# A change to a kernel

A Trainium2 kernel in raw Bass. Each change is traced through the code before it is run; then its result is given, and at the end why.

## The inputs

From the reference program:

~~~python
kernel_name = 'mk_adaln_d1_jaxref_r4_8f7cc7'
_drawn_inputs = setup_inputs
def setup_inputs(seed: int=0):
    np.random.seed(seed)
    _w = jnp.asarray
    def _L0_attn_setup():
        import jax, jax.numpy as jnp
        import numpy as np
        import math
        DIM = 256
        H = 16
        DK = DIM // H
        SEG = 128
        NN = 2
        DIL = 4
        B, L = (2, 2048)
        def _attn(q, k, v):
            scores = jnp.einsum('bshqd,bshkd->bshqk', q, k) / math.sqrt(q.shape[-1])
            a = jax.nn.softmax(scores, axis=-1)
            return jnp.einsum('bshqk,bshkd->bshqd', a, v)
        key = jax.random.key(seed)
        ks = jax.random.split(key, 9)
        scale = 1.0 / math.sqrt(DIM)
        def lin(k):
            return jax.random.normal(k, (DIM, DIM), jnp.float32) * scale
        return {'x': jax.random.normal(ks[0], (B, L, DIM), jnp.float32), 'Wq': lin(ks[1]), 'bq': jnp.zeros((DIM,), jnp.float32), 'Wk': lin(ks[2]), 'bk': jnp.zeros((DIM,), jnp.float32), 'Wv': lin(ks[3]), 'bv': jnp.zeros((DIM,), jnp.float32), 'Wo': lin(ks[4]), 'bo': jnp.zeros((DIM,), jnp.float32)}
    _L0_attn_in = _L0_attn_setup()
    def _L0_ffn_setup():
        import jax, jax.numpy as jnp
        import numpy as np
        B, N, D, E, R, K = (4, 512, 256, 8, 64, 2)
        key = jax.random.key(seed)
        ks = jax.random.split(key, 5)
        scale = 0.02
        return {'x': jax.random.normal(ks[0], (B, N, D), dtype=jnp.float32), 'gate_w': jax.random.normal(ks[1], (D, E), dtype=jnp.float32) * scale, 'Wu': jax.random.normal(ks[2], (E, D, R), dtype=jnp.float32) * scale, 'Wv': jax.random.normal(ks[3], (E, D, R), dtype=jnp.float32) * scale, 'Wo': jax.random.normal(ks[4], (E, R, D), dtype=jnp.float32) * scale}
    _L0_ffn_in = _L0_ffn_setup()
    _L0_c = _w((lambda *s: np.random.randn(*s).astype(np.float32) * 0.05)(8, 256))
    _L0_wmod = _w((lambda *s: np.random.randn(*s).astype(np.float32) * 0.05)(256, 6 * 256) * 256 ** (-0.5))
    _d = {'L0_attn_x': _L0_attn_in['x'], 'L0_attn_Wq': _L0_attn_in['Wq'], 'L0_attn_bq': _L0_attn_in['bq'], 'L0_attn_Wk': _L0_attn_in['Wk'], 'L0_attn_bk': _L0_attn_in['bk'], 'L0_attn_Wv': _L0_attn_in['Wv'], 'L0_attn_bv': _L0_attn_in['bv'], 'L0_attn_Wo': _L0_attn_in['Wo'], 'L0_attn_bo': _L0_attn_in['bo'], 'L0_ffn_gate_w': _L0_ffn_in['gate_w'], 'L0_ffn_Wu': _L0_ffn_in['Wu'], 'L0_ffn_Wv': _L0_ffn_in['Wv'], 'L0_ffn_Wo': _L0_ffn_in['Wo'], 'L0_c': _L0_c, 'L0_wmod': _L0_wmod}
    _x0 = _d['L0_attn_x']
    _d['L0_attn_x'] = jax.random.normal(jax.random.fold_in(jax.random.key(seed), 1), (8, 2048, 256), dtype=_x0.dtype)
    del _x0
    return _d
def setup_inputs(seed=0):
    import zlib
    import numpy as np
    out = dict(_drawn_inputs(seed))
    spreads = {'L0_attn_bq': (0.0, 0.8),
     'L0_attn_bk': (0.0, 0.8),
     'L0_attn_bv': (0.0, 0.1),
     'L0_attn_bo': (0.0, 0.332)}
    factors = {'L0_ffn_gate_w': 8.0, 'L0_ffn_Wu': 8.0, 'L0_ffn_Wv': 8.0, 'L0_ffn_Wo': 8.0}
    for name, (base, spread) in spreads.items():
        noise = np.random.default_rng([zlib.crc32(name.encode()), seed]).standard_normal(out[name].shape)
        drawn = base * np.exp(spread * noise) if base else spread * noise
        out[name] = jnp.asarray(drawn.astype(out[name].dtype))
    for name, factor in factors.items():
        out[name] = (out[name] * factor).astype(out[name].dtype)
    return out
~~~

## The kernel

This version passes the check below. Parts that the changes do not touch are left out, as marked.

~~~python
from contextlib import ExitStack
import concourse.bass as bass
from concourse import mybir
ALU = mybir.AluOpType
ACT = mybir.ActivationFunctionType
AX_X = mybir.AxisListType.X
F32 = mybir.dt.float32
F32R = mybir.dt.float32r
BF16 = mybir.dt.bfloat16
U32 = mybir.dt.uint32
P = 128
DIM = 256
CH = DIM // P
HEADS = 16
DK = DIM // HEADS
HP = HEADS // CH
DIL = 4
ND = P // DIL
NG = 5
NEXP, RANK = 8, 64
# ... lines 21 to 26 left out
Q_PARTS = [0, 0, 1, 0, 2, 1]
K_PARTS = [0, 1, 0, 2, 0, 1]
VW = DK + 1
HC = 32
OW = 4 * VW + HC
RING = 4
PROBS = 4
MOD_LOADS = 3
# ... lines 35 to 43 stand in the diff
KD_CLEAR = 10
BLOCKS_CLEAR = 11
SETUP_P = 13
def view(ap, dims):
    return bass.AP(ap.tensor, ap.offset, [ap.ap[0]] + [list(d) for d in dims])
def wait(eng, sem, value):
    if not (isinstance(value, int) and value <= 0):
        eng.wait_ge(sem, value)
def wait_apart(eng, sem, value, passed):
    if not (isinstance(value, int) and value <= 0):
        eng.wait_ge(sem, value)
        eng.sem_inc(passed, 1)
def adaln_block(nc, x, wq, bq, wk, bk, wv, bv, wo, bo, gate_w, w_up, w_gate, w_down, c, wmod, out):
    batches, length, _ = x.shape
    segs = length // P
    pairs = batches * segs // 2
    seq_pairs = segs // 2
    seq_shift = seq_pairs.bit_length() - 1
    assert seq_pairs == 1 << seq_shift and pairs % RING == 0 and 2 * RING == 8
# ... lines 63 to 65 left out
    with ctx:
        def sb(name, shape, dt=F32):
            return ctx.enter_context(nc.sbuf_tensor(name, shape, dt))
        def sem(name):
            return ctx.enter_context(nc.semaphore(name))
        vseg_words = ND * HEADS * VW
        v_scr = nc.dram_tensor("v_scr", [batches * (segs + 4), ND, HEADS * VW], F32, kind="Internal").ap()
        g_scr = nc.dram_tensor("g_scr", [batches, 3 * DIM], F32, kind="Internal").ap()
# ... lines 74 to 79 left out
        bqk = sb("bqk", [P, 2, CH])
        bv_bc = sb("bv_bc", [P, DIM])
        modT = sb("modT", [P, 4 * CH * batches + 1])
        onehot = sb("onehot", [P, NG], F32)
        cT = sb("cT", [P, CH, batches])
        sT_c = sb("sT_c", [P, CH, batches])
        QS = sb("QS", [P, RING, HP, CH, 2 * P], BF16)
        KS = sb("KS", [P, RING, HP, CH, 2 * P], BF16)
        KD = sb("KD", [P, HP * CH, PLACES, ND], BF16)
        v_ring = sb("v_ring", [P, RING, 2 * HEADS * VW + 16])
# ... lines 90 to 102 left out
        x_in = sb("x_in", [P, 2, 2, DIM])
        x_res = sb("x_res", [P, 2, 2, DIM])
        gates = sb("gates", [P, 2, 3 * DIM])
# ... lines 106 to 120 left out
        xn2 = sb("xn2", [P, 2, DIM])
# ... lines 122 to 136 left out
        y32 = sb("y32", [P, 2, DIM])
        sT_hi = sb("sT_hi", [P, 2, 4, P], F32R)
        sT_lo = sb("sT_lo", [P, 2, 4, P], F32R)
        gates8 = view(o_grp[0:batches, 0, 0, 0:1], [(1, 3 * DIM)])
        bo8 = view(o_grp[0:batches, 12, 0, 0:1], [(1, DIM)])
        gtmp = view(x_res[0:batches, 0, 0, 0:1], [(2 * DIM, 2), (1, 2 * DIM)])
        stage = view(QS[:, 0, 0, 0, 0:2 * P].bitcast(F32), [(1, 8192)])
        stage_o = view(probs[:, 0, 0, 0, 0:1], [(1, 512)])
        ps_m = [ctx.enter_context(nc.psum_tensor(f"ps_m{n}", [P, 512], F32)) for n in range(2)]
        ps_s = [ctx.enter_context(nc.psum_tensor(f"ps_s{n}", [P, 512], F32)) for n in range(2)]
        ps_o = [ctx.enter_context(nc.psum_tensor(f"ps_o{n}", [P, 512], F32)) for n in range(2)]
        ps_d = [ctx.enter_context(nc.psum_tensor(f"ps_d{n}", [P, 512], F32)) for n in range(2)]
# ... lines 149 to 153 left out
        gates_out = sem("gates_out")
        pads_out = sem("pads_out")
        setup_v = sem("setup_v")
        setup_p = sem("setup_p")
        setup_a = sem("setup_a")
# ... lines 159 to 165 stand in the diff
        stored = sem("stored")
        xT_done = sem("xT_done")
        qkv_done = sem("qkv_done")
        mT_done = sem("mT_done")
        oT_done = sem("oT_done")
# ... lines 171 to 183 left out
        rs1_done = sem("rs1_done")
        h_full = sem("h_full")
        h_evac = sem("h_evac")
        h_split = sem("h_split")
        qk_evac = sem("qk_evac")
        qk_high = sem("qk_high")
        qk_split = sem("qk_split")
        v_evac = sem("v_evac")
        kd_done = sem("kd_done")
# ... lines 193 to 231 left out
        def on(pair):
            return not isinstance(pair, int) or 0 <= pair < pairs
        def done(pair):
            return min(max(pair + 1, 0), pairs) if isinstance(pair, int) else pair + 1
        def rows_of(t, pair):
            if isinstance(pair, int):
                return t[pair]
            return t[bass.ds(pair, 1)].rearrange("a p i d -> (a p) i d")
        def run_steps(eng, step):
            for p in range(-4, pairs + 2):
                step(p, p % RING)
        def seq_of(pair):
            return pair >> seq_shift
        def v_slot(pair):
            return (pair + 2 * seq_of(pair)) * 2 + 2
        @block.sync
        def _(sp):
            loads = 0
            def const_load(dst, src, loaded=const_in):
                sp.dma_start(dst, src).then_inc(loaded, 16)
                return 1
            def staged(at, n):
                return stage[:, at:at + n]
# ... lines 255 to 259 left out
            const_load(stage_mod[:, :, 0:2 * DIM], wmod_by_rows[:, :, 0:2 * DIM], mods_in)
            sp.dma_start(x_in[:, 0, :, :], rows_of(x_pairs, 0)).then_inc(x_loaded, 16)
            for n, w in enumerate((wq, wk, wv)):
                const_load(staged(512 * n, 512).rearrange("p (k n) -> p k n", k=CH),
                           w.rearrange("(k p) n -> p k n", p=P), qkv_in)
            with nc.allow_non_contiguous_dma(reason="small constants, once"):
                for n, b in enumerate((bq, bk)):
                    for k in range(CH):
                        const_load(bqk[:, n, k:k + 1],
                                   bass.AP(b.tensor, k * P, [[1, DK], [DK, HP], [1, 1]]), qkv_in)
            const_load(bv_bc[:, :], bass.AP(bv.tensor, 0, [[0, P], [1, DIM]]), qkv_in)
            sp.wait_ge(x_loaded, 16)
            sp.dma_start(x_in[:, 1, :, :], rows_of(x_pairs, 1)).then_inc(x_loaded, 16)
            for n, w in enumerate((w_up, w_gate)):
# ... lines 274 to 279 left out
            loads += const_load(stage_mod[:, :, 2 * DIM:6 * DIM], wmod_by_rows[:, :, 2 * DIM:6 * DIM])
            for j in range(HP):
                for k in range(CH):
                    row = (2 * j + k) % HP * DK
                    loads += const_load(stage_o[row:row + DK, (j // 4) * DIM:(j // 4 + 1) * DIM],
                                        wo[(k * HP + j) * DK:(k * HP + j + 1) * DK, :])
            loads += const_load(bo8[:, :], bass.AP(bo.tensor, 0, [[0, batches], [1, DIM]]))
            loads += const_load(gatew[:, :, :], gate_w.rearrange("(k p) e -> p k e", p=P))
            assert loads == CONST_LOADS
            sp.wait_ge(setup_p, BLOCKS_CLEAR)
            for e in (0, segs + 2):
                sp.dma_start(bass.AP(v_scr.tensor, e * vseg_words,
                                     [[HEADS * VW, 2 * ND], [(segs + 4) * vseg_words, batches], [1, HEADS * VW]]),
                             view(v_blk[0:2 * ND, 0, 0, 0, 0:1], [(0, batches), (1, HEADS * VW)])
                             ).then_inc(pads_out, 16)
            def maxima(pair, u, i):
                wait_apart(sp, mT_evac, 2 * pair + i + 1, settled)
                wait_apart(sp, m_in[i], 32 * pair, settled)
                for a in range(2):
                    row = STACK + a * NG
# ... lines 300 to 314 stand in the diff
                wait_apart(sp, x_loaded, 16 * p, settled)
                wait_apart(sp, xT_done, p - 1, settled)
                sp.dma_start(x_in[:, u % 2, :, :], rows_of(x_pairs, p)).then_inc(x_loaded, 16)
            def step(p, u):
                if RING <= p < pairs - RING:
# ... lines 320 to 324 left out
                if on(p - 1):
# ... lines 326 to 328 left out
                    sp.dma_start(gates[:, (u + 1) % 2, :],
                                 bass.AP(g_scr.tensor, seq_of(p - 1) * (3 * DIM), [[0, P], [1, 3 * DIM]])
# ... lines 331 to 337 left out
                    wait_apart(sp, vblk_done, 2 * p + 1, settled)
                    load_near_v(0, v_slot(p + 1))
                if on(p):
                    maxima(p, u, 1)
                a = (u + 3) % RING
# ... lines 343 to 351 stand in the diff
                    sp.dma_start(rows_of(out_pairs, p - 2), x_res[:, u % 2, :, :]).then_inc(stored, 16)
                if on(p + 3):
                    wait_apart(sp, v_out, 16 * (p + 3), settled)
                    wait_apart(sp, v_evac, p + 4, settled)
                    at = v_slot(p + 3)
                    sp.dma_start(
                        bass.AP(v_scr.tensor, at * vseg_words, [[HEADS * VW, ND], [vseg_words, 2], [1, HEADS * VW]]),
# ... lines 359 to 364 left out
            def load_near_v(i, slot):
                for half in range(2):
                    sp.dma_start(v_dil[half * 2 * ND:(half + 1) * 2 * ND, i, :],
                                 neighbours(slot + half)).then_inc(vdil_in[i], 16)
# ... lines 369 to 371 left out
            for n in range(2):
                sp.wait_ge(m_in[n], 32 * pairs)
                sp.wait_ge(stack_in[n], 96 * pairs)
        @block.tensor
        def _(pe):
            def split_mm(dst, stat, mov, first, last):
                (s_hi, s_lo), (m_hi, m_lo) = stat, mov
                nc.tensor.matmul(dst, s_hi, m_hi, start=first, stop=False)
                nc.tensor.matmul(dst, s_hi, m_lo, start=False, stop=False)
                return nc.tensor.matmul(dst, s_lo, m_hi, start=False, stop=last)
            def w(at, n):
                return w_hi[:, at:at + n], w_lo[:, at:at + n]
            mods = stage[:, 5120:8192].rearrange("p (k n) -> p k n", k=CH)
            def modulations(first):
                for n, m in ((0, 1), (1, 0)) if first else ((2, 4), (3, 3)):
                    for k in range(CH):
# ... lines 388 to 400 stand in the diff
            pe.wait_ge(setup_a, 2)
            pe.wait_ge(mods_in, 16 * MOD_LOADS)
            modulations(True)
            pe.wait_ge(setup_p, KD_CLEAR)
            def bank_left(p, last, *before):
                wait(pe, *last)
                if not 2 * RING <= p < pairs - 2 * RING:
                    for use in before:
                        wait(pe, *use)
            def x_transposed(p, u):
                pe.wait_ge(ln1_done, p + 1)
                bank_left(p, (s2_done, 2 * done(p - 5)), (qk_evac, 2 * done(p - 1)))
                for k in range(CH):
                    for i in range(2):
                        mm = nc.tensor.transpose(ps_d[0][:, (2 * k + i) * P:(2 * k + i + 1) * P],
                                                 x_in[:, u % 2, i, k * P:(k + 1) * P], ident[:, :])
                mm.then_inc(xT_done, 1)
            def down(p, i):
# ... lines 419 to 421 left out
                for e in range(4):
                    mm = split_mm(ps_d[1][:, i * DIM:(i + 1) * DIM], (sT_hi[:, i, e, :], sT_lo[:, i, e, :]),
                                  w(4096 + e * DIM, DIM), e == 0, e == 3)
                if i == 1:
                    mm.then_inc(down_done, 1)
            def maxima_transposed(p, i):
# ... lines 428 to 433 left out
                for a in range(2):
                    mm = nc.tensor.transpose(maxT[:, a * 64:(a + 1) * 64].bitcast(BF16),
                                             mparts[:, a, :, :].rearrange("p g h -> p (g h)"), identb[:, :])
                mm.then_inc(mT_done, 1)
            def experts_transposed(p, i):
# ... lines 439 to 443 left out
                for e in range(4):
                    mm = nc.tensor.transpose(ps_d[1][:, e * P:(e + 1) * P], s_act[:, i, e * P:(e + 1) * P],
                                             ident[:, :])
                mm.then_inc(sT_done, 1)
            def project(p, n):
                pe.wait_ge(h_split, p + 1)
                if p == 0 and n == 0:
                    pe.wait_ge(setup_v, QKV_READY)
                if n == 1:
                    bank_left(p, (mT_evac, 2 * done(p - 3)), (qk_evac, 2 * p + 1))
# ... lines 454 to 460 stand in the diff
                bank_left(p, (sT_split, 2 * done(p - 5)), (oT_split, done(p - 5)), (v_evac, p))
                for i in range(2):
                    for kk in range(CH):
                        mm = split_mm(ps_d[1][:, i * DIM:(i + 1) * DIM],
                                      (h_hi[:, kk, i * P:(i + 1) * P], h_lo[:, kk, i * P:(i + 1) * P]),
                                      w(1024 + kk * DIM, DIM), kk == 0, kk == CH - 1)
                mm.then_inc(qkv_done, 1)
            def o_transposed(p):
                pe.wait_ge(osum_done, 2 * p + 2)
                bank_left(p, (v_evac, done(p + 4)), (sT_split, 2 * done(p - 1)))
                for k in range(CH):
                    for i in range(2):
                        mm = nc.tensor.transpose(
                            ps_d[1][:, (2 * k + i) * P:(2 * k + i + 1) * P],
                            o_sum[:, i, k * HP:(k + 1) * HP, :].rearrange("p h c -> p (h c)"), ident[:, :])
                mm.then_inc(oT_done, 1)
            def project_out(p):
                pe.wait_ge(oT_split, p + 1)
                bank_left(p, (qk_evac, 2 * done(p + 4)), (mT_evac, 2 * done(p + 1)), (s2_done, 2 * done(p - 1)))
                for i in range(2):
                    for kk in range(CH):
                        mm = split_mm(ps_d[0][:, i * DIM:(i + 1) * DIM],
                                      (oT_hi[:, kk, i * P:(i + 1) * P], oT_lo[:, kk, i * P:(i + 1) * P]),
                                      w(1536 + kk * DIM, DIM), kk == 0, kk == CH - 1)
                mm.then_inc(attn_done, 1)
            def g_transposed(p):
                pe.wait_ge(ln2_done, p + 1)
                pe.wait_ge(mT_evac, min(2 * p + 5, 2 * pairs) if isinstance(p, int) else 2 * p + 5)
                for k in range(CH):
                    for i in range(2):
                        mm = nc.tensor.transpose(ps_d[0][:, (2 * k + i) * P:(2 * k + i + 1) * P],
                                                 xn2[:, i, k * P:(k + 1) * P], ident[:, :])
                mm.then_inc(gT_done, 1)
            def gate_logits(p):
                pe.wait_ge(g_evac, p + 1)
                for i in range(2):
                    for kk in range(CH):
                        mm = nc.tensor.matmul(lgts[:, i * NEXP:(i + 1) * NEXP], g32[:, kk, i * P:(i + 1) * P],
                                              gatew[:, kk, :], start=(kk == 0), stop=(kk == CH - 1))
                mm.then_inc(lg_done, 1)
            def experts_up(p, i, n):
# ... lines 502 to 508 left out
                for kk in range(CH):
                    mm = split_mm(ps_d[1 - n][:, :],
                                  (g_hi[:, kk, i * P:(i + 1) * P], g_lo[:, kk, i * P:(i + 1) * P]),
                                  w(2048 + 1024 * n + 512 * kk, ER), kk == 0, kk == CH - 1)
                mm.then_inc(uv_done, 1)
            def near_keys(rows, j, k, r):
# ... lines 515 to 522 stand in the diff
                    pe.wait_ge(kd_done, min(2 * p + 3, 2 * pairs) if isinstance(p, int) else 2 * p + 3)
                if t == HP:
                    pe.wait_ge(kd_done, 2 * done(p + 1))
                wait(pe, max_done, 16 * p + t - 1)
                bank = ps_m[t % 2]
                own = slice(i * P, (i + 1) * P)
                for k in range(CH):
                    q = QS[0:STACK, u, j, k, own]
                    nc.tensor.matmul(bank[:, 2 * k * P:(2 * k + 1) * P], q, KS[0:STACK, u, j, k, own],
                                     start=True, stop=True)
                    mm = nc.tensor.matmul(bank[:, (2 * k + 1) * P:(2 * k + 2) * P], q,
                                          near_keys(STACK, j, k, 2 * u + i), start=True, stop=True)
                mm.then_inc(sm_done, 1)
# ... lines 536 to 541 stand in the diff
                    pe.wait_ge(m_in[i], 32 * (p + 1))
                wait(pe, exp_done, 16 * p + t - 1)
                bank = ps_s[t % 2]
                own = slice(i * P, (i + 1) * P)
                for k in range(CH):
                    q = QS[0:ROWS, u, j, k, own]
                    nc.tensor.matmul(bank[:, 2 * k * P:(2 * k + 1) * P], KS[0:ROWS, u, j, k, own], q,
                                     start=True, stop=True)
                    mm = nc.tensor.matmul(bank[:, (2 * k + 1) * P:(2 * k + 2) * P],
                                          near_keys(ROWS, j, k, 2 * u + i), q, start=True, stop=True)
                mm.then_inc(ss_done, 1)
            def probs_times_v(p, u, t):
# ... lines 554 to 562 left out
                bank = ps_o[n % 2]
                for k in range(CH):
                    at = (2 * (t % 2) + k) * OW
                    pr = probs[:, t % PROBS, k, :, :]
                    mm = nc.tensor.matmul(bank[:, at:at + 4 * VW], pr[:, 1, :],
                                          v_blk[:, i, k * HP + j, :, :].rearrange("p g w -> p (g w)"),
                                          start=True, stop=True)
                    if n == 7:
                        mm = nc.tensor.matmul(bank[:, at + 4 * VW:at + NG * VW], pr[:, 0, :],
                                              v_own[:, u, i, k * HP + j, :], start=True, stop=True)
                if t % 2 and n < 7:
                    for h in range(4):
                        half, k = divmod(h, CH)
                        v = v_own[:, u, i, k * HP + j - 1 + half, 0:1]
                        mm = nc.tensor.matmul(bank[h * HC:(h + 1) * HC, 512 - P:512], view(v, [(1, HC)]),
                                              probs[:, (t - 1 + half) % PROBS, k, 0, :], start=True, stop=True)
                mm.then_inc(av_done, 1)
            def own_transposed(p, n):
                pe.wait_ge(own_evac, 7 * p + n + 1)
                nc.tensor.transpose(view(ps_o[n % 2][:, 4 * VW:4 * VW + 1], [(OW, 4), (1, HC)]),
                                    own_sb[:, n % 2, :], ident[:, :]).then_inc(own_back, 1)
            def step(p, u):
                for t in range(16):
                    if t in (0, 2) and on(p - 2):
# ... lines 587 to 593 stand in the diff
                    if t == 4 and on(p + 3):
                        project_v(p + 3)
                    if t == 4 and on(p):
                        maxima_transposed(p, 1)
                    if t == 5 and on(p - 1):
# ... lines 599 to 611 left out
                    if on(p + 1):
                        scores_for_max(p + 1, (u + 1) % RING, t)
# ... lines 614 to 617 left out
                    if t < 2 and on(p - 1):
                        probs_times_v(p - 1, (u + 3) % RING, t + 14)
# ... lines 620 to 629 left out
        def _(act):
            act.wait_ge(mods_in, 16 * MOD_LOADS)
            nc.scalar.activation(sT_c[:, :, :], cT[:, :, :], ACT.Tanh, scale=0.5).then_inc(setup_a, 1)
            act.wait_ge(setup_v, SILU_READY)
            nc.scalar.activation(sT_c[:, :, :], sT_c[:, :, :], ACT.Copy, scale=0.5).then_inc(setup_a, 1)
            def near_rows(near):
                nc.scalar.activation(KD[STACK:P, :, near:PLACES:4, :],
                                     view(v_ring[STACK:P, 0, 2 * HEADS * VW:2 * HEADS * VW + 1],
                                          [(0, HEADS), (0, (PLACES - near + 3) // 4), (0, ND)]),
                                     ACT.Identity, bias=onehot[STACK:P, near:near + 1]).then_inc(setup_a, 1)
            act.wait_ge(setup_p, KD_CLEAR)
            for near in range(2):
                near_rows(near)
            act.wait_ge(setup_v, MODS_READY)
            def mod(n, k, pair):
                return modT[:, bass.ds((n * CH + k) * batches + seq_of(pair), 1)]
            def modulated(p, n, full, high, full_done):
                for k in range(CH):
                    ins = nc.scalar.activation(full[:, k, :], ps_d[0][:, k * 2 * P:(k + 1) * 2 * P],
                                               ACT.Identity, scale=mod(n, k, p), bias=mod(n + 1, k, p))
                ins.then_inc(full_done, 1)
                act.wait_ge(full_done, p + 1)
                return nc.scalar.activation(high[:, :, :].rearrange("p k t -> p (k t)"),
# ... lines 653 to 659 stand in the diff
                for first in ((2 * seg + 4) % 16, (2 * seg - 1) % 16):
                    for place in range(first, PLACES, 16):
                        ins = nc.scalar.activation(KD[0:STACK, :, place, :], src, ACT.Copy)
                ins.then_inc(kd_done, 1)
            def v_blocks(p, i):
# ... lines 665 to 677 left out
            def own_copy(p, n):
                act.wait_ge(av_done, 16 * p + 2 * n + 2)
                wait(act, own_back, 7 * p + n - 1)
                nc.scalar.activation(own_sb[:, n % 2, :], ps_o[n % 2][:, 512 - P:512],
                                     ACT.Copy).then_inc(own_evac, 1)
            def max_evac(p, i):
                act.wait_ge(mT_done, 2 * p + i + 1)
                wait(act, m_in[1 - i], 32 * (p + i))
# ... lines 686 to 696 stand in the diff
                wait(act, stack_in[n], 96 * p)
                nc.scalar.activation(parts[:, n, 0, :], qk32[:, n, :, :].rearrange("p k t -> p (k t)"),
                                     ACT.Copy).then_inc(qk_high, 1)
            def s_copy(p, i):
                act.wait_ge(sT_done, 2 * p + i + 1)
# ... lines 702 to 704 left out
            def tanh_u(p, i):
                act.wait_ge(uv_done, 4 * p + 2 * i + 1)
                wait(act, s1_done, 2 * p + i)
                nc.scalar.activation(th[:, :], ps_d[1][:, :], ACT.Tanh, scale=0.5).then_inc(th_done, 1)
            def step(p, u):
                for t in range(16):
                    if t == 0 and on(p - 1):
                        own_copy(p - 1, 6)
                    if t >= 4 and t % 2 == 0 and on(p):
                        own_copy(p, (t - 4) // 2)
                    if t == 4 and on(p):
# ... lines 716 to 724 stand in the diff
                        act.wait_ge(xT_done, p + 4)
                        wait(act, qkv_done, 3 * (p + 3))
                        modulated(p + 3, 0, h32, h_hi, h_full).then_inc(h_evac, 1)
                    if t == 5 and on(p - 1):
                        act.wait_ge(oT_done, p)
# ... lines 730 to 749 left out
                    if t == 7 and on(p + 2):
                        if isinstance(p, int) and p == -2:
                            near_copy(0, 0, 0)
                        near_copy(p + 2, (u + 2) % RING, 1)
# ... lines 754 to 759 left out
                    if t == 14 and on(p + 3) and not (isinstance(p, int) and p == -3):
                        near_copy(p + 3, (u + 3) % RING, 0)
            run_steps(act, step)
        @block.vector
        def _(dve):
            setup = [0]
            def setup_inc(ins):
                ins.then_inc(setup_v, 1)
                setup[0] += 1
                dve.wait_ge(setup_v, setup[0])
            setup_inc(nc.vector.memset(v_own[:, :, :, :, DK:VW], 1.0))
            setup_inc(nc.vector.memset(v_ring[:, :, 2 * HEADS * VW:2 * HEADS * VW + 16], 0.0))
            dve.wait_ge(setup_a, 1)
            setup_inc(nc.vector.scalar_tensor_tensor(out=sT_c[:, :, :], in0=sT_c[:, :, :], scalar=1.0,
                                                     in1=cT[:, :, :], op0=ALU.add, op1=ALU.mult))
            assert setup[0] == SILU_READY
            by_channel = view(stage[:, 0:1], [(P, 2 * CH * CH), (1, DK), (DK, HP)])
            values = slice(2 * CH * DIM, 3 * CH * DIM)
            def ordered(w):
                return w[:, 0:2 * CH * DIM].rearrange("p (b c j) -> p b c j", c=DK, j=HP)
            def low(at, raw):
                n = raw.shape[-1]
                return nc.vector.tensor_tensor(w_lo[:, at:at + n], raw, w_hi[:, at:at + n].bitcast(F32), ALU.subtract)
            def qkv_weights():
                dve.wait_ge(qkv_in, 16 * QKV_LOADS)
                setup_inc(nc.vector.tensor_copy(ordered(w_hi), by_channel))
                setup_inc(nc.vector.tensor_tensor(ordered(w_lo), by_channel, ordered(w_hi).bitcast(F32),
                                                  ALU.subtract))
                setup_inc(nc.vector.tensor_copy(w_hi[:, values], stage[:, values]))
                setup_inc(low(2 * CH * DIM, stage[:, values]))
                setup_inc(nc.vector.tensor_scalar(bqk[:, 0, :], bqk[:, 0, :], 0.25, None, ALU.mult))
                assert setup[0] == QKV_READY
            def modulations(first):
# ... lines 793 to 799 stand in the diff
                rest = slice(2048, 5120)
                setup_inc(nc.vector.tensor_copy(w_hi[:, 1536:2048], stage_o))
                setup_inc(nc.vector.tensor_copy(w_hi[:, rest], stage[:, rest]))
                setup_inc(low(1536, stage_o))
                setup_inc(low(2048, stage[:, rest]))
# ... lines 805 to 811 stand in the diff
                setup_inc(nc.vector.tensor_scalar(gtmp[:, 1, :], raw, -0.25, None, ALU.min))
                setup_inc(nc.vector.scalar_tensor_tensor(out=gtmp[:, 1, :], in0=raw, scalar=0.0, in1=gtmp[:, 1, :],
# ... lines 814 to 822 stand in the diff
                dve.wait_ge(pads_out, 32)
                for g in range(4):
                    setup_inc(nc.vector.memset(v_blk[g * ND:(g + 1) * ND, :, :, g, DK:VW], 4.0))
            def layer_norm_stats(src, st, mv, ve, free_sem, free_val, own, at, done):
                for i in range(2):
                    nc.vector.bn_stats(st[:, i, :], src(i)).then_inc(own, 1)
                wait_apart(dve, own, at + 2, settled)
                for i in range(2):
                    nc.vector.bn_aggr(mv[:, i, :], st[:, i, :]).then_inc(own, 1)
                dve.wait_ge(own, at + 4)
                wait(dve, free_sem, free_val)
                nc.vector.tensor_scalar(ve[:, :], mv[:, :, 1], EPS, None, ALU.add).then_inc(done, 1)
            def norm1_stats(p, u):
                dve.wait_ge(x_loaded, 16 * (p + 1))
                layer_norm_stats(lambda i: x_in[:, u % 2, i, :], st1, mv1, ve1, rs1_done, p, own_ln1, 4 * p, ln1_var)
            def norm1(p, u):
                dve.wait_ge(rs1_done, p + 1)
# ... lines 840 to 843 left out
            def max_parts(p, i):
# ... lines 845 to 848 left out
                for g, at in ((2 * i, 4), (2 - 2 * i, 6)):
                    ins = nc.vector.tensor_scalar(negm[:, g:g + 2, :].rearrange("p g h -> p h g"),
                                                  m[:, :, at:at + 2], -1.0, None, ALU.mult)
# ... lines 852 to 859 left out
            def maxima(p, t):
                i, j = divmod(t, HP)
                dve.wait_ge(sm_done, 16 * p + t + 1)
                if j == 0:
                    wait(dve, mp_done, 2 * p + i - 1)
                nc.vector.tensor_reduce(mx[:, i, j, :, :].rearrange("p k s -> p (k s)"),
                                        ps_m[t % 2][:, :].rearrange("p (s n) -> p s n", n=ND),
                                        AX_X, ALU.max).then_inc(max_done, 1)
            def normalise(p, n):
# ... lines 869 to 875 left out
                bank = ps_o[n % 2]
# ... lines 877 to 890 left out
            def attn_out(p, u):
# ... lines 892 to 894 left out
                g = gates[:, u % 2, 0:DIM]
                nc.vector.tensor_tensor(xn2[:, :, :], ps_d[0][:, :].rearrange("p (i d) -> p i d", i=2),
                                        view(g, [(0, 2), (1, DIM)]), ALU.mult).then_inc(attn_evac, 1)
# ... lines 898 to 947 left out
            def experts_out(p, u):
                dve.wait_ge(down_done, p + 1)
                wait(dve, res_done, p)
                nc.vector.tensor_tensor(y32[:, :, :], ps_d[1][:, :].rearrange("p (i d) -> p i d", i=2),
                                        view(gates[:, u % 2, DIM:DIM + 1], [(0, 2), (1, DIM)]),
                                        ALU.mult).then_inc(y_done, 1)
            def low_part(dst, full, high, done):
                nc.vector.tensor_tensor(dst, full, high.bitcast(F32), ALU.subtract).then_inc(done, 1)
            def flat(t):
                return t.rearrange("p k t -> p (k t)")
            def s_low(p, i):
                dve.wait_ge(sT_evac, 2 * p + i + 1)
# ... lines 960 to 973 stand in the diff
                    if t == 0 and on(p - 2):
                        gated_v(p - 2, 1)
                    if t == 0 and on(p):
                        max_parts(p, 1)
                    if t in (0, 2) and on(p - 2):
# ... lines 979 to 981 left out
                    if t == 3 and on(p + 4) and not (isinstance(p, int) and p == -4):
# ... lines 983 to 986 left out
                    if t == 6 and on(p + 4) and not (isinstance(p, int) and p == -4):
# ... lines 988 to 1008 left out
                    if t == 4 and on(p + 3):
                        v_copy(p + 3, (u + 3) % RING)
                    if t >= 5 and t % 2 and on(p):
                        normalise(p, (t - 5) // 2)
                    if on(p + 1):
                        maxima(p + 1, t)
                    if t == 1 and on(p - 1):
# ... lines 1016 to 1025 stand in the diff
            nc.gpsimd.memset(onehot[:, :], 0.0).then_inc(setup_p, 1)
            nc.gpsimd.memset(ident[:, :], 0.0).then_inc(setup_p, 1)
            nc.gpsimd.memset(identb[:, :], 0.0).then_inc(setup_p, 1)
            nc.gpsimd.memset(neg_half[:, :], -0.5).then_inc(setup_p, 1)
            pool.wait_ge(setup_p, 4)
            count = 4
            for a in range(2):
                nc.gpsimd.affine_select(out=onehot[STACK:P, :], in_=onehot[STACK:P, :], compare_op=ALU.not_equal,
                                        fill=1.0, base=-a * NG, pattern=[[-1, NG]],
                                        channel_multiplier=1).then_inc(setup_p, 1)
                count += 1
                pool.wait_ge(setup_p, count)
            assert count == ONEHOT_READY
            for m in (ident, identb):
                nc.gpsimd.affine_select(out=m[:, :], in_=m[:, :], compare_op=ALU.not_equal, fill=1.0, base=0,
                                        pattern=[[-1, P]], channel_multiplier=1).then_inc(setup_p, 1)
            nc.gpsimd.iota(iota8[:, :], pattern=[[1, NEXP]], base=0, channel_multiplier=0,
                           allow_small_or_imprecise_dtypes=True).then_inc(setup_p, 1)
            nc.gpsimd.memset(view(KD[0:STACK, 0, 0, 0:2].bitcast(F32), [(PLACES * ND // 2, HEADS), (1, 3 * ND // 2)]),
                             0.0).then_inc(setup_p, 1)
            nc.gpsimd.memset(v_blk[:, :, :, :, :], 0.0).then_inc(setup_p, 1)
            def clear_own_rows(first):
                nc.gpsimd.memset(view(KS[STACK:P, first, 0, 0, 0:2].bitcast(F32), [(1, 4096)]),
                                 0.0).then_inc(setup_p, 1)
            pool.wait_ge(setup_p, BLOCKS_CLEAR)
            def qk_parts(p, n):
# ... lines 1052 to 1054 left out
                at = 2 * (2 * p + n)
                nc.gpsimd.tensor_tensor(x32, x32, high, ALU.subtract).then_inc(own_qk, 1)
                wait_apart(pool, own_qk, at + 1, settled)
                nc.gpsimd.tensor_scalar(mid, x32, 1.0, 0.0, ALU.mult, ALU.add).then_inc(own_qk, 1)
                pool.wait_ge(own_qk, at + 2)
                nc.gpsimd.tensor_tensor(low, x32, mid, ALU.subtract).then_inc(qk_split, 1)
            def sum_groups(p, i):
                pool.wait_ge(norm_done, 8 * p + 4 * i + 4)
                wait(pool, oT_done, p)
                at = 2 * (2 * p + i)
# ... lines 1065 to 1067 left out
                pool.wait_ge(own_os, at + 1)
                nc.gpsimd.tensor_tensor(o_sum[:, i, :, :], o[:, :, 0, :], o[:, :, 1, :],
                                        ALU.add).then_inc(own_os, 1)
                pool.wait_ge(own_os, at + 2)
# ... lines 1072 to 1089 left out
            def step(p, u):
                for t in range(16):
                    if t == 0 and on(p - 2):
                        expert_weight(p - 2, 1)
                    if t == 1 and on(p + 3):
                        pool.wait_ge(h_evac, p + 4)
                        wait(pool, qkv_done, 3 * (p + 3))
                        nc.gpsimd.tensor_tensor(flat(h_lo), flat(h32), flat(h_hi).bitcast(F32),
                                                ALU.subtract).then_inc(h_split, 1)
                    if t == 2 and on(p - 1):
                        sum_groups(p - 1, 1)
                    if t == 3 and on(p - 1):
                        pool.wait_ge(res_loaded, 32 * p)
                        r = (u + 1) % 2
                        nc.gpsimd.tensor_tensor(x_res[:, r, :, :], x_res[:, r, :, :],
                                                view(gates[:, r, 2 * DIM:2 * DIM + 1], [(0, 2), (1, DIM)]),
# ... lines 1106 to 1115 stand in the diff
                        inv_std(ve2, rs2, ln2_var, p - 1, rs2_done)
                    if t == 10 and on(p - 2):
                        last_sum(p - 2, u)
                    if t == 12 and on(p):
                        sum_groups(p, 0)
# ... lines 1121 to 1126 left out
def kernel(**inputs):
# ... lines 1128 to 1137 left out
    for i, (shape, dtype) in enumerate(_OUTS):
# ... lines 1139 to 1144 left out
~~~

## The check

Each version is built for the chip and then run in the instruction-level simulator with its race detector on. The run must end, and the outputs must be finite and agree with the reference within bounds. A version can fail by a data race, a semaphore race, a deadlock, NaN or inf, wrong values, a read of memory that it has not written, or a refusal by the build. The simulator fills memory that was never written with NaN and refuses most reads of bytes that still belong to an earlier tile.

## Change 1, to the kernel above

~~~diff
--- before.py
+++ after.py
@@ -35,9 +35,10 @@
 QKV_LOADS = 8
 CONST_LOADS = 24
 SILU_READY = 3
-QKV_READY = 8
-MODS_READY = 10
+MODS_READY = 5
+QKV_READY = 10
 WEIGHTS_READY = 14
+OTHERS_READY = 29
 SETUP_V = 31
 SETUP_A = 6
 ONEHOT_READY = 6
@@ -159,7 +160,7 @@
         setup_t = sem("setup_t")
         x_loaded = sem("x_loaded")
         res_loaded = sem("res_loaded")
-        stack_in = [sem("q_stacked"), sem("k_stacked")]
+        stack_in = [sem("k_stacked"), sem("q_stacked")]
         v_out = sem("v_out")
         vdil_in = [sem("vdil_in0"), sem("vdil_in1")]
         m_in = [sem("m_in0"), sem("m_in1")]
@@ -300,15 +301,15 @@
                     sp.dma_start(QS[row:row + NG, u, :, :, i * P:(i + 1) * P].rearrange("g j k q -> g (j k) q"),
                                  mT[0:NG * HEADS, a, :]).then_inc(m_in[i], 16)
             def stacks(pair, u, n):
-                if pair == 1 and n == 0:
+                if pair == 1 and n == 1:
                     sp.wait_ge(setup_v, WEIGHTS_READY)
-                if pair == 2 and n == 0:
-                    sp.wait_ge(setup_v, SETUP_V)
+                if pair == 2 and n == 1:
+                    sp.wait_ge(setup_v, OTHERS_READY)
                 wait_apart(sp, qk_split, 2 * pair + n + 1, settled)
                 wait_apart(sp, ss_done, 16 * (pair - RING + 1), settled)
                 wait_apart(sp, stack_in[n], 96 * pair, settled)
-                dst = (QS, KS)[n]
-                for blk, part in enumerate((Q_PARTS, K_PARTS)[n]):
+                dst = (KS, QS)[n]
+                for blk, part in enumerate((K_PARTS, Q_PARTS)[n]):
                     sp.dma_start(dst[blk * DK:(blk + 1) * DK, u, :, :, :].rearrange("c j k t -> c j (k t)"),
                                  parts[:, n, part, :]).then_inc(stack_in[n], 16)
             def load_x(p, u):
@@ -343,9 +344,11 @@
                 if on(p + 3):
                     for n in range(2):
                         stacks(p + 3, a, n)
-                        if n == 0 and isinstance(p, int) and p < RING - 1 and on(p + 5):
+                        if n == 0 and p < RING - 1 and on(p + 5):
                             load_x(p + 5, u + 1)
-                if on(p + 1):
+                        if n == 0 and p == -1:
+                            maxima(0, 0, 0)
+                if on(p + 1) and p >= 0:
                     maxima(p + 1, (u + 1) % RING, 0)
                 if on(p - 2):
                     wait_apart(sp, res_done, p - 1, settled)
@@ -388,13 +391,13 @@
                         at = (n * CH + k) * batches
                         for kk in range(CH):
                             col = m * DIM + k * P
-                            mm = nc.tensor.matmul(ps_m[0][:, at:at + batches], mods[:, kk, col:col + P],
+                            mm = nc.tensor.matmul(ps_o[0][:, at:at + batches], mods[:, kk, col:col + P],
                                                   sT_c[:, kk, :], start=(kk == 0), stop=(kk == CH - 1))
                 mm.then_inc(setup_t, 1)
             def gate_rows():
                 for n, m in enumerate((2, 5)):
                     for kk in range(CH):
-                        mm = nc.tensor.matmul(ps_m[1][0:batches, n * DIM:(n + 1) * DIM], sT_c[:, kk, :],
+                        mm = nc.tensor.matmul(ps_o[1][0:batches, n * DIM:(n + 1) * DIM], sT_c[:, kk, :],
                                               mods[:, kk, m * DIM:(m + 1) * DIM],
                                               start=(kk == 0), stop=(kk == CH - 1))
                 mm.then_inc(setup_t, 1)
@@ -454,7 +457,7 @@
                 for k in range(CH):
                     for kk in range(CH):
                         mm = split_mm(ps_d[0][:, k * 2 * P:(k + 1) * 2 * P],
-                                      w(512 * n + kk * DIM + k * P, P),
+                                      w(512 * (1 - n) + kk * DIM + k * P, P),
                                       (h_hi[:, kk, :], h_lo[:, kk, :]), kk == 0, kk == CH - 1)
                 mm.then_inc(qkv_done, 1)
             def project_v(p):
@@ -515,8 +518,6 @@
                 return KD[0:rows, 2 * j + k, 2 * r:2 * r + 4, :].rearrange("p s n -> p (s n)")
             def scores_for_max(p, u, t):
                 i, j = divmod(t, HP)
-                if t == 0 and p == 0:
-                    pe.wait_ge(setup_v, SETUP_V)
                 if t == 0:
                     pe.wait_ge(stack_in[0], 96 * (p + 1))
                     pe.wait_ge(stack_in[1], 96 * (p + 1))
@@ -536,6 +537,7 @@
             def scores_for_exp(p, u, t):
                 i, j = divmod(t, HP)
                 if t == 0 and p == 0:
+                    pe.wait_ge(setup_v, SETUP_V)
                     pe.wait_ge(setup_a, SETUP_A)
                     pe.wait_ge(const_in, 16 * CONST_LOADS)
                 if j == 0:
@@ -587,7 +589,7 @@
                         experts_transposed(p - 2, t // 2)
                     if t == 1 and on(p + 3):
                         x_transposed(p + 3, (u + 3) % RING)
-                    if t == 2 and p == -2:
+                    if t == 6 and p == -2:
                         pe.wait_ge(const_in, 16 * CONST_LOADS)
                         modulations(False)
                         gate_rows()
@@ -653,7 +655,7 @@
                                             full[:, :, :].rearrange("p k t -> p (k t)"), ACT.Copy)
             def near_copy(p, u, i):
                 if i == 0:
-                    act.wait_ge(stack_in[1], 96 * (p + 1))
+                    act.wait_ge(stack_in[0], 96 * (p + 1))
                 wait(act, ss_done, 16 * (p - 3) + 8 * i + 8)
                 seg = 2 * u + i
                 src = view(KS[0:STACK, u, 0, 0, i * P:i * P + 1], [(2 * P, HEADS), (DIL, ND)])
@@ -686,11 +688,13 @@
                 nc.scalar.activation(mT[0:NG * HEADS, :, :].rearrange("p a q -> p (a q)"),
                                      maxT.bitcast(BF16), ACT.Copy).then_inc(mT_evac, 1)
             def qk_copy(p, n):
+                if p == 0:
+                    act.wait_ge(setup_v, QKV_READY)
                 act.wait_ge(qkv_done, 3 * p + 2 * n + 1)
                 wait(act, qk_split, 2 * (p - 1) + n + 1)
                 for k in range(CH):
                     ins = nc.scalar.activation(qk32[:, n, k, :], ps_d[0][:, k * 2 * P:(k + 1) * 2 * P], ACT.Identity,
-                                               scale=(0.25, 1.0)[n], bias=bqk[:, n, k:k + 1])
+                                               scale=(1.0, 0.25)[n], bias=bqk[:, 1 - n, k:k + 1])
                 ins.then_inc(qk_evac, 1)
             def high_copy(p, n):
                 act.wait_ge(qk_evac, 2 * p + n + 1)
@@ -716,9 +720,8 @@
                         max_evac(p, 1)
                     if t == 4 and on(p + 3):
                         high_copy(p + 3, 0)
-                    if t == 15 and p == -3:
-                        for near in range(2, 4):
-                            near_rows(near)
+                    if t == 2 and p in (-2, -1):
+                        near_rows(p + 4)
                     if t in (0, 2) and on(p - 2):
                         s_copy(p - 2, t // 2)
                     if t == 1 and on(p + 3):
@@ -793,7 +796,7 @@
                 half = CH * batches
                 for n in range(2) if first else range(2, 4):
                     setup_inc(nc.vector.tensor_scalar(modT[:, n * half:(n + 1) * half],
-                                                      ps_m[0][:, n * half:(n + 1) * half],
+                                                      ps_o[0][:, n * half:(n + 1) * half],
                                                       1.0 if n % 2 == 0 else 0.0, None, ALU.add))
             def other_weights():
                 dve.wait_ge(const_in, 16 * CONST_LOADS)
@@ -805,7 +808,7 @@
                 assert setup[0] == WEIGHTS_READY
             def gate_rows():
                 raw = gates8[:, 0:2 * DIM]
-                setup_inc(nc.vector.tensor_copy(raw, ps_m[1][0:batches, :]))
+                setup_inc(nc.vector.tensor_copy(raw, ps_o[1][0:batches, :]))
                 setup_inc(nc.vector.tensor_scalar(gtmp[:, 0, :], raw, 0.25, None, ALU.max))
                 setup_inc(nc.vector.scalar_tensor_tensor(out=gtmp[:, 0, :], in0=raw, scalar=0.0, in1=gtmp[:, 0, :],
                                                          op0=ALU.is_ge, op1=ALU.mult))
@@ -814,9 +817,9 @@
                                                          op0=ALU.is_lt, op1=ALU.mult))
                 setup_inc(nc.vector.tensor_tensor(raw, gtmp[:, 0, :], gtmp[:, 1, :], ALU.add))
                 setup_inc(nc.vector.tensor_tensor(gates8[:, 2 * DIM:3 * DIM], gates8[:, 0:DIM], bo8[:, :], ALU.mult))
-            def own_rows():
-                dve.wait_ge(setup_p, SETUP_P)
-                for u in range(RING):
+            def own_rows(first):
+                dve.wait_ge(setup_p, SETUP_P if first else SETUP_P - 1)
+                for u in range(first, first + 2):
                     rows = KS[STACK:P, u, :, :, :].rearrange("p j k t -> p (j k t)")
                     setup_inc(nc.vector.tensor_scalar(rows, rows, onehot[STACK:P, OWN:NG], None, ALU.add))
             def block_sums():
@@ -960,14 +963,16 @@
                 low_part(flat(sT_lo[:, i, :, :]), ps_d[1][:, :], flat(sT_hi[:, i, :, :]), sT_split)
             def step(p, u):
                 for t in range(16):
-                    if t == 15 and p == -3:
+                    if t == 15 and p == -2:
                         other_weights()
-                    if t == 15 and p == -2:
                         dve.wait_ge(setup_t, 3)
                         modulations(False)
                         gate_rows()
-                        own_rows()
                         block_sums()
+                        own_rows(0)
+                        assert setup[0] == OTHERS_READY
+                    if t == 15 and p == -1:
+                        own_rows(2)
                         assert setup[0] == SETUP_V
                     if t == 4 and p == 0:
                         dve.wait_ge(gates_out, 16)
@@ -1016,10 +1021,10 @@
                         normalise(p - 1, 7)
             norm1_stats(0, 0)
             norm1(0, 0)
-            qkv_weights()
             dve.wait_ge(setup_t, 1)
             modulations(True)
             assert setup[0] == MODS_READY
+            qkv_weights()
             run_steps(dve, step)
         @block.gpsimd
         def _(pool):
@@ -1106,10 +1111,10 @@
                                                 ALU.add).then_inc(xb_done, 1)
                     if t == 4 and on(p + 4):
                         inv_std(ve1, rs1, ln1_var, p + 4, rs1_done)
-                    if t == 7 and p in (-4, -2):
-                        pool.wait_ge(*((rs1_done, 1) if p == -4 else (qk_split, 4)))
-                        clear_own_rows(p + 4)
-                        pool.wait_ge(setup_p, SETUP_P if p == -2 else SETUP_P - 1)
+                    if t == 2 and p in (-2, -1):
+                        pool.wait_ge(h_split, p + 4)
+                        clear_own_rows(2 * p + 4)
+                        pool.wait_ge(setup_p, SETUP_P if p == -1 else SETUP_P - 1)
                     if t in (4, 6) and on(p + 3):
                         qk_parts(p + 3, (t - 4) // 2)
                     if t == 8 and on(p - 1):
~~~

### Trace

1. The hunks, in order.
- Constants: MODS_READY 5, QKV_READY 10, new OTHERS_READY 29.
- `stack_in` names swapped.
- `stacks`: n=0 is now K, n=1 is Q; the two setup waits move to n=1.
- SP step: `isinstance` dropped; `maxima(0, 0, 0)` moved between the two stacks of pair 2.
- PE `modulations` and `gate_rows` write `ps_o` instead of `ps_m`.
- `project` uses `w(512 * (1 - n) ...)`.
- `scores_for_max` loses its SETUP_V wait; `scores_for_exp` gains it.
- PE late modulations move from t=2 to t=6 of p=-2.
- `near_copy` waits on `stack_in[0]`.
- `qk_copy`: new wait, scale and bias swapped.
- ACT `near_rows(2)`, `(3)` move to t=2 of p=-2, -1.
- DVE reads `ps_o`; `own_rows` split; `other_weights` moves to p=-2; `qkv_weights` follows the modulations.
- Pool clears move to t=2 of p=-2, -1.

2. Counts of `setup_v`. Two memsets and one product give 3. `modulations(True)` adds 2: 5 = MODS_READY. `qkv_weights` adds 5: 10. `other_weights` adds 4: 14. `modulations(False)` adds 2: 16. `gate_rows` adds 7 (copy, max, product, min, product, add, mult): 23. `block_sums` adds 4: 27. `own_rows(0)` adds 2: 29. `own_rows(2)` adds 2: 31 = SETUP_V. Every assert holds, and each increment is followed by DVE's own wait.

3. Is the K/Q swap complete? Stage holds wq at 0 and wk at 512; n=0 takes `w(512...)`, K. Its scale is 1.0 and its bias `bqk[:, 1]`, K's. n=1 takes w at 0, scale 0.25 and `bqk[:, 0]`, which DVE multiplied by 0.25. `dst = (KS, QS)[n]` takes `parts[:, n, part, :]` with the matching part lists. `high_copy` guards `parts[:, n]` by `stack_in[n]`, filled by the same n. `near_copy` reads KS and waits `stack_in[0]`, now K. Scores wait on both, 96 = 6 DMAs of 16. Values agree.

4. Is the bias ready for ACT? ACT's opening wait is now only 5, before `bqk` is scaled. `if p == 0: act.wait_ge(setup_v, QKV_READY)` stands in `qk_copy`, and DVE itself waited for `qkv_in` before reaching 10. That covers both columns.

5. Is stage overwritten too early? Stage is 8192 words over QS, 2048 words per ring slot. Slot 0 (0..2047) holds the qkv weights; the Q stack of pair 0 waits `qk_split` 2, which follows projections that waited for 10. Slot 1 (2048..4095) is up/gate weights; Q of pair 1 waits 14, after both the high and low passes. Slot 2 (4096..6143) contains down weights and part of mods; Q of pair 2 waits 29, after DVE's `dve.wait_ge(setup_t, 3)`, hence after PE read mods. Slot 3 comes later on the same SP. K goes to KS, which stage does not cover, so moving the waits to n=1 exposes nothing.

6. PSUM. PE's first modulations use columns 0..31 of `ps_o[0]` (batches 8); DVE reads them and reaches 5. PE's second round at p=-2 t=6 comes after `project(0, 0)`, which waited for 10, so the read is over. The bits cleared by the new groups matter to nobody: each is closed before the next. DVE reads columns 32..63 and `ps_o[1]` after setup_t 3. The next use of `ps_o` is `probs_times_v(0)`, behind `scores_for_exp(0)` and its wait for 31. Meanwhile `ps_m` has no setup user, so `scores_for_max(0)` needs no bank wait there.

7. What else went with the wait removed from `scores_for_max`? It reads QS and KS rows 0:STACK and KD rows 0:STACK. The stacks are covered by `stack_in`, KD by `kd_done` and by PE's earlier wait for KD_CLEAR. Rows STACK and up, touched by `own_rows` and `near_rows`, are not read. `scores_for_exp` does read them, behind SETUP_V 31 and SETUP_A 6 (2 + 2 + 1 + 1).

8. KS own rows. `clear_own_rows(first)` covers 4096 fp32 words, 8192 bf16, two slots of 4096. `2 * p + 4` gives 0 and 2. `setup_p` goes 11, 12, 13. `own_rows(0)` waits for 12 and edits slots 0, 1; `own_rows(2)` waits for 13 and edits 2, 3. DVE's in-place add follows the completed clear. K stacks write partitions 0..95 only, so they are disjoint from the clears on 96..127. Pool's `h_split` waits for 2 and 3 are met by its own t=1 instructions of the same steps.

9. Deadlock at p=-2. SP: `stacks(1, 0)` needs `qk_split` 3, then `load_x(3)`, then Q waits for 14. DVE reaches t=15 needing `x_loaded` 48, issued by SP at p=-3, and `v_copy(1)`, fed by PE at t=4. PE reaches t=6 with no need of pair 1's stacks. ACT at t=14 runs `near_copy(1, ..., 0)`, needing `stack_in[0]` 192: that is the K stack, issued before SP blocks. `high_copy(1, n)` needs only 96. No cycle forms.

10. Deadlock at p=-1. SP: `stacks(2, 0)`, `load_x(4)`, then `maxima(0, 0, 0)` waits for `mT_evac` 1. That needs PE's scores 0..7 of pair 0, using pair 0's stacks and the near copies. At t=8 PE wants `kd_done` 4, from ACT's `near_copy(1, ..., 1)` at t=7; that needs `high_copy(2, 1)` at most, with `stack_in[1]` 192, released by 14. None waits for `stacks(2, 1)`. The `v_scr` store of pair 2 stood behind this maxima before too. The maxima writes QS rows from STACK in slot 0, whose stage words DVE finished by 10. The other maxima keep their place through `p >= 0`, so i=0 of pair 0 is issued exactly once.

11. SETUP_V at the end of p=-1: DVE needs `sm_done` up to 15 before its t=15 block, and PE reaches those with `max_done` feedback. PE first needs 31 at `scores_for_exp(0)`; DVE arrives without it. `v_blocks` and the `g_scr` store are in omitted lines, so their waits on setup are not shown; SP itself passes 29, above gate rows' 23, before step 0.

12. Remaining: `near_rows(p + 4)` gives 2 and 3 once each, on KD[STACK:P], disjoint from `near_copy`. `p` is always an integer in `run_steps`, so the dropped `isinstance` is harmless. Late LN2 columns of `modT` are written by 16, well before pair 0's second norm.

13. The riskiest new access is Q of pair 2 over staged mods, closed by OTHERS_READY behind `setup_t` 3; next is the K stack before SP blocks, closed by order in `stacks`. A residual chance lies in omitted waits on SETUP_V, which now comes one step later. The forecast is a pass.

Verdict before the run: it passes the check (chance of passing: 86 in 100).

### Result

The version passed the check. It also gave the right result on a Trainium2 chip.

## Why change 1 passed

A near version failed with a data race:

~~~text
PsumBankConflict: PSUM bank conflict (core 0): PE WRITE(ps_m0) and the earlier DVE READ(ps_m0) both use PSUM bank 0, partitions 0-31, and nothing orders them: the earlier instruction is DVE instruction #39 and engine PE is only synchronized with DVE instructions through #30.
Prior Instruction I-40699 : DVE TensorScalarPtr wait:S[setup_v]>=15 out=[dt.float32@modT_set+48:[[65, 128], [1, 16]]] in=[dt.float32@ps_m0_set+48:[[512, 128], [1, 16]], 0] op0=AluOpType.add reverse0=False op1=AluOpType.bypass reverse1=False apply_transpose=False is_tensor_scalar_addr=False is_scalar_tensor_tensor=False is_tensor_tensor_scan=False negate_second_output=False  update:S[setup_v]++1
[cut]
~~~

From that version to this one:

~~~diff
--- before.py
+++ after.py
@@ -392,5 +392,5 @@
                         for kk in range(CH):
                             col = m * DIM + k * P
-                            mm = nc.tensor.matmul(ps_m[0][:, at:at + batches], mods[:, kk, col:col + P],
+                            mm = nc.tensor.matmul(ps_o[0][:, at:at + batches], mods[:, kk, col:col + P],
                                                   sT_c[:, kk, :], start=(kk == 0), stop=(kk == CH - 1))
                 mm.then_inc(setup_t, 1)
@@ -398,5 +398,5 @@
                 for n, m in enumerate((2, 5)):
                     for kk in range(CH):
-                        mm = nc.tensor.matmul(ps_m[1][0:batches, n * DIM:(n + 1) * DIM], sT_c[:, kk, :],
+                        mm = nc.tensor.matmul(ps_o[1][0:batches, n * DIM:(n + 1) * DIM], sT_c[:, kk, :],
                                               mods[:, kk, m * DIM:(m + 1) * DIM],
                                               start=(kk == 0), stop=(kk == CH - 1))
@@ -797,5 +797,5 @@
                 for n in range(2) if first else range(2, 4):
                     setup_inc(nc.vector.tensor_scalar(modT[:, n * half:(n + 1) * half],
-                                                      ps_m[0][:, n * half:(n + 1) * half],
+                                                      ps_o[0][:, n * half:(n + 1) * half],
                                                       1.0 if n % 2 == 0 else 0.0, None, ALU.add))
             def other_weights():
@@ -809,5 +809,5 @@
             def gate_rows():
                 raw = gates8[:, 0:2 * DIM]
-                setup_inc(nc.vector.tensor_copy(raw, ps_m[1][0:batches, :]))
+                setup_inc(nc.vector.tensor_copy(raw, ps_o[1][0:batches, :]))
                 setup_inc(nc.vector.tensor_scalar(gtmp[:, 0, :], raw, 0.25, None, ALU.max))
                 setup_inc(nc.vector.scalar_tensor_tensor(out=gtmp[:, 0, :], in0=raw, scalar=0.0, in1=gtmp[:, 0, :],
~~~

The easiest break is dropping `pe.wait_ge(setup_v, SETUP_V)` from `scores_for_max`. Pair 0's first scores take `bank = ps_m[t % 2]`, and for t=0 `wait(pe, max_done, 16 * p + t - 1)` is -1, so no wait is issued. Nothing else printed there makes PE wait for DVE's late setup reads.

The near version kept those reads in `ps_m`. Its message names a DVE read at `ps_m0_set+48`, 16 columns, after `setup_v>=15`. That is n=3 of `modulations(False)`, the increment from 15 to 16. The PE write is likely pair 0's first score matmul; the message names only PE and `ps_m0`. PE was synchronized with DVE through #30, and the read is #39. `gate_rows` on `ps_m[1]` has likely the same exposure (not run).

In the passing kernel before the change, the removed SETUP_V wait protected these banks. Here the setup matmuls and reads use `ps_o[0]` and `ps_o[1]`. Their next user is `probs_times_v` for pair 0, later on PE than `scores_for_exp`, where `pe.wait_ge(setup_v, SETUP_V)` waits for 31, above both 16 and gate rows' first copy at 17.

The deciding rule is in the message and the Trainium skill's PSUM page: two engines on one bank and quadrant must be ordered.

The trace in hindsight. The forecast was right. Step 6 decided it, with step 7: the late reads sit in `ps_o`, the next `ps_o` user is behind the wait for 31, and `ps_m` has no setup user left. The near version's message confirms that the removed wait was what ordered `ps_m`.

Step 13 ranked the Q stack of pair 2 as the riskiest access; the near run shows that the bank move also carried weight. The position of `project` before the second modulations (step 6), the waits of `v_blocks` and the `g_scr` store (step 11) and the late use of `modT` (step 12) rested on left-out lines. The pass settles those doubts for the simulator, as well as the deadlock questions of steps 9 and 10; the chip run gave the right result.

To carry over. When a setup wait moves from one consumer to a later one, list every PSUM bank that the setup phase still reads, and check that the bank's next user on another engine is ordered after those reads, by the moved wait or by another.
